# A change to a kernel

A Trainium2 kernel in raw Bass. Each change is traced through the code before it is run; then its result is given, and at the end why.

## The inputs

The reference program's inputs, by name, type and shape:

~~~text
x: float32 [8, 256, 512]
ctx_2048: float32 [8, 256, 512]
L0_xattn_Wh: float32 [4, 128, 128]
L0_xattn_wg_w: float32 [512, 512]
L0_xattn_wo_w: float32 [512, 512]
L0_xattn_gn_gamma: float32 [512]
L0_xattn_gn_beta: float32 [512]
L0_ffn_w1: float32 [1408, 512]
L0_ffn_w2: float32 [512, 1408]
L0_ffn_w3: float32 [1408, 512]
L1_xattn_Wi: float32 [1536, 16]
L1_xattn_bi: float32 [16]
L1_xattn_Wf: float32 [1536, 16]
L1_xattn_bf: float32 [16]
L1_xattn_ln_scale: float32 [512]
L1_ffn_norm_w: float32 [512]
L1_ffn_gate_w: float32 [32, 512]
L1_ffn_w13: float32 [32, 512, 512]
L1_ffn_w2: float32 [32, 256, 512]
L1_ffn_shared_gate_w: float32 [512, 256]
L1_ffn_shared_up_w: float32 [512, 256]
L1_ffn_shared_down_w: float32 [256, 512]
~~~

## The kernel

This version passes the check below. Parts that the changes do not touch are left out, as marked.

~~~python
from contextlib import ExitStack, contextmanager
import numpy as np
import concourse.bass as bass
from concourse import mybir
ALU = mybir.AluOpType
ACT = mybir.ActivationFunctionType
AX = mybir.AxisListType
F32 = mybir.dt.float32
BF16 = mybir.dt.bfloat16
I32 = mybir.dt.int32
U32 = mybir.dt.uint32
ds = bass.ds
P = 128
B, S, D = 8, 256, 512
# ... lines 15 to 32 left out
NE, TOPK, FI = 32, 4, 256
CAP = 2 * T * TOPK // NE
RT = CAP // P
KI = FI // P
ROUTES = NE * RT
# ... lines 38 to 50 left out
        before = self.n
# ... lines 52 to 69 left out
    before = (r[:, None] < r[None, :]).astype(np.float32)
# ... lines 71 to 151 left out
def retention(nc, st, sem, sbuf, psum, a, x, x_rows, ctx_rows, ident, powers, tern, w_mean, raw, upto):
# ... lines 153 to 178 left out
    with ExitStack() as sa:
# ... lines 180 to 198 left out
        xn_ready, xt_ps, ct_ps, xt_sb, ct_sb = (sem(n) for n in ("xn_ready", "xt_ps", "ct_ps", "xt_sb", "ct_sb"))
# ... lines 200 to 271 left out
        def _(act):
            def batch(b):
                for c in range(CB):
                    act.wait_ge(xt_ps, 2 * b + c + 1)
# ... lines 276 to 290 left out
        def _(pe):
# ... lines 292 to 309 left out
            def batch(b, i, u, first=False):
                for c in range(CB):
# ... lines 312 to 314 left out
                    turn(ring[2 * c], xn[:, c, :], xt_ps)
# ... lines 316 to 673 left out
def mlstm(nc, st, sem, sbuf, psum, scratch_dram, a, x, ctx_rows, ident, powers, upto):
# ... lines 675 to 682 left out
    with ExitStack() as sa:
# ... lines 684 to 695 left out
        dve_step, xn_ready, xt_ps, ct_ps, xt_sb, ct_sb, g_ps, g_sb = (
            sem("m_" + n) for n in ("dve_step", "xn_ready", "xt_ps", "ct_ps", "xt_sb", "ct_sb", "g_ps", "g_sb"))
# ... lines 698 to 733 left out
        def _(dve):
# ... lines 735 to 738 left out
            def normalise(b):
                norm.stats(steps, [x[:, ds(CB * b + c, 1), :] for c in range(CB)], LN_EPS)
                dve.wait_ge(norm.rstd_ready, b + 1)
                if not isinstance(b, int) or b:
                    dve.wait_ge(xt_ps, 2 * b)
# ... lines 744 to 765 left out
        def _(act):
            def batch(b, u, i):
                if not isinstance(i, int) or i:
                    act.wait_ge(stored[u], 64 * i)
                for c in range(CB):
                    act.wait_ge(xt_ps, 2 * b + c + 1)
# ... lines 772 to 782 left out
        def _(pe):
            def batch(b, u, i, first=False):
                for c in range(CB):
# ... lines 786 to 790 left out
                    last.then_inc(xt_ps, 1)
# ... lines 792 to 860 left out
    with ExitStack() as sh:
# ... lines 862 to 914 left out
        def _(pool):
# ... lines 916 to 943 left out
            pool.sem_inc(x_added, OPEN_X)
# ... lines 945 to 951 left out
        def _(act):
# ... lines 953 to 970 left out
            act.sem_inc(d_ready, OPEN_D)
            act.sem_inc(h_sb, OPEN_H)
# ... lines 973 to 984 left out
        def _(pe):
# ... lines 986 to 1005 left out
            pe.sem_inc(pv_ps, OPEN_PV)
# ... lines 1007 to 1015 left out
        def _(dve):
# ... lines 1017 to 1042 left out
            dve.sem_inc(c_ready, OPEN_C)
            dve.sem_inc(h_read, OPEN_R)
# ... lines 1045 to 1053 left out
def experts(nc, st, sem, sbuf, psum, scratch_dram, eo_d, a, x, ident, powers, out):
    r_d = scratch_dram("r_d", [T, D])
    logits = sbuf(st, "logits", [P, NT, NE])
    route = sbuf(st, "route", [P, ROUTES], I32)
    slot = sbuf(st, "slot", [P, NT * TOPK], I32)
    wk = sbuf(st, "wk", [P, NT, TOPK])
    unit_tile = sbuf(st, "unit_tile", [P, ROUTES + 2], I32)
    unit_ends = sbuf(st, "unit_ends", [P, NE], I32)
# ... lines 1062 to 1071 left out
    with ExitStack() as sa:
# ... lines 1073 to 1093 left out
        (e_in, w_in, gwt_ps, gwt_sb, dve_step, xl_ready, base_ready, ms_ready, me_ready, rr_ready, r_ready, r_free,
         r_ps, rt_sb, l_ps, l_sb, g_ps, u_ps, sil_ready, av_ready, d_ps, added) = (
            sem("e_" + n) for n in ("in", "w_in", "gwt_ps", "gwt_sb", "dve_step", "xl_ready", "base_ready", "ms_ready",
                                    "me_ready", "rr_ready", "r_ready", "r_free", "r_ps", "rt_sb", "l_ps", "l_sb",
                                    "g_ps", "u_ps", "sil_ready", "av_ready", "d_ps", "added"))
        r_out = [sem(f"e_r_out{u}") for u in range(2)]
        OPEN = 2
        block = sa.enter_context(nc.Block())
        @block.sync
        def _(sp):
# ... lines 1104 to 1112 left out
            sp.sem_inc(r_free, OPEN)
            with sp.Fori(0, B // 2) as i:
                for u in range(2):
# ... lines 1116 to 1119 left out
                    sp.sem_inc(r_free, 1)
        @block.gpsimd
        def _(pool):
            pool.sem_inc(base_ready, OPEN)
# ... lines 1124 to 1131 left out
        def _(dve):
            steps = Steps(dve, dve_step)
            dve.sem_inc(av_ready, OPEN)
# ... lines 1135 to 1137 left out
            def prepare(b, u):
                norm.stats(steps, [x[:, ds(CB * b + c, 1), :] for c in range(CB)], LN_EPS)
                dve.wait_ge(norm.rstd_ready, b + 1)
                dve.wait_ge(base_ready, OPEN + b)
# ... lines 1142 to 1149 left out
                dve.wait_ge(r_ps, OPEN + b - 1)
# ... lines 1151 to 1153 left out
            def finish(b):
# ... lines 1155 to 1159 left out
                dve.wait_ge(d_ps, OPEN + b)
                nc.vector.tensor_tensor(av[:], gsil[:], ubank[:], ALU.mult).then_inc(av_ready, 1)
                dve.wait_ge(d_ps, OPEN + b + 1)
                dve.wait_ge(base_ready, OPEN + b + 1)
# ... lines 1164 to 1168 left out
            dve.sem_inc(added, 1)
            dve.sem_inc(l_sb, 1)
# ... lines 1171 to 1178 left out
        def _(act):
# ... lines 1180 to 1184 left out
            def silu(b):
                act.wait_ge(r_ps, OPEN + b + 1)
# ... lines 1187 to 1190 left out
                act.wait_ge(av_ready, OPEN + b)
# ... lines 1192 to 1198 left out
        def _(pe):
# ... lines 1200 to 1203 left out
            pe.sem_inc(r_ps, OPEN)
            pe.sem_inc(d_ps, OPEN)
            pe.wait_ge(gwt_sb, 1)
            pe.wait_ge(w_in, 48)
            def batch(b, u):
# ... lines 1209 to 1226 left out
                pe.wait_ge(av_ready, OPEN + b + 1)
# ... lines 1228 to 1236 left out
    with ExitStack() as sr:
# ... lines 1238 to 1292 left out
        def _(pe):
            pe.sem_inc(hot_used, 2)
# ... lines 1295 to 1309 left out
        def _(dve):
# ... lines 1311 to 1323 left out
                steps.did(nc.vector.tensor_tensor(oh[:, k], iota[:, 0:NE].unsqueeze(1).to_broadcast([P, NT, NE]),
                                                  ef[:, :, k:k + 1].to_broadcast([P, NT, NE]), ALU.is_equal))
            steps.settle()
            steps.then(nc.vector.tensor_tensor(mask[:], oh[:, 0], oh[:, 1], ALU.add))
            steps.then(nc.vector.tensor_tensor(mask[:], mask[:], oh[:, 2], ALU.add))
            nc.vector.tensor_tensor(maskb[:].rearrange("p (t n) -> p t n", n=NE), mask[:], oh[:, 3], ALU.add).then_inc(mask_ready, 1)
            steps.then(nc.vector.memset(offs[:, 0, :], 0.0))
            dve.wait_ge(ex_ready, 1)
            steps.then(nc.vector.tensor_reduce(es[:], ex[:], AX.X, ALU.add))
            steps.then(nc.vector.reciprocal(es[:], es[:]))
            steps.did(nc.vector.tensor_tensor(wk[:], ex[:], es[:].unsqueeze(2).to_broadcast([P, NT, TOPK]), ALU.mult))
            dve.wait_ge(ranked, 1)
            for t in range(NT - 1):
                steps.then(nc.vector.tensor_tensor(offs[:, t + 1, :], offs[:, t, :], cnt_bank[:, t * NE:(t + 1) * NE], ALU.add))
            steps.then(nc.vector.tensor_tensor(tiles[:], offs[:, NT - 1, :], cnt_bank[:, (NT - 1) * NE:NT * NE], ALU.add))
            steps.then(nc.vector.tensor_scalar(tiles[:], tiles[:], float(CAP), 1.0, ALU.min, ALU.max))
            steps.then(nc.vector.tensor_copy(tiles_i[:], tiles[:]))
            steps.then(nc.vector.tensor_scalar(tiles_i[:], tiles_i[:], P - 1, None, ALU.add))
            steps.then(nc.vector.tensor_scalar(tiles_i[:], tiles_i[:], P.bit_length() - 1, None, ALU.arith_shift_right))
            steps.then(nc.vector.tensor_copy(tiles[:], tiles_i[:]))
            steps.did(nc.vector.tensor_scalar(unit[:], tok[:, 0:1], float(T), None, ALU.add))
            steps.then(nc.vector.tensor_tensor_scan(ends[:], tiles[:], offs[:, 0, :], 0.0, ALU.add, ALU.add))
            steps.did(nc.vector.tensor_copy(unit_ends[:], ends[:]))
            steps.did(nc.vector.tensor_scalar(past[:], ends[:], unit[:], None, ALU.is_le))
            steps.then(nc.vector.tensor_scalar(tiles[:], tiles[:], -1.0, float(RT), ALU.mult, ALU.add))
            steps.did(nc.vector.tensor_scalar(rounds[:], unit_ends[:, NE - 1:NE], 1, None, ALU.add))
            steps.then(nc.vector.tensor_tensor(past[:], past[:], tiles[:], ALU.mult))
            steps.did(nc.vector.tensor_scalar(rounds[:], rounds[:], 1, None, ALU.arith_shift_right))
            steps.then(nc.vector.tensor_reduce(utile[:], past[:], AX.X, ALU.add))
            steps.then(nc.vector.tensor_scalar(utile[:], utile[:], unit[:], float(ROUTES - 1), ALU.add, ALU.min))
            nc.vector.tensor_copy(utile_w[:], utile[:].to_broadcast([P, P])).then_inc(mask_ready, 1)
            steps.did(nc.vector.memset(fill[:], float(ROUTES - 1)))
            steps.then(nc.vector.tensor_tensor(pos[:], offs[:], rank_bank[:].rearrange("p (t n) -> p t n", n=NE), ALU.add))
            for k in range(TOPK):
                steps.did(nc.vector.tensor_tensor(prod[:, k], oh[:, k], pos[:], ALU.mult))
            steps.settle()
            for k in range(TOPK):
                steps.did(nc.vector.tensor_reduce(pk[:, :, k], prod[:, k], AX.X, ALU.add))
            steps.settle()
            flat = lambda v: v[:].rearrange("p t k -> p (t k)")
            steps.did(nc.vector.tensor_copy(pi[:], pk[:]))
            steps.did(nc.vector.tensor_scalar(sf[:], flat(pk), float(CAP - 1), None, ALU.min))
            steps.then(nc.vector.tensor_scalar(inb[:], flat(pk), float(CAP), None, ALU.is_lt))
            steps.did(nc.vector.tensor_scalar(li[:], pi[:], P - 1, None, ALU.bitwise_and))
            steps.then(nc.vector.tensor_scalar(bi[:], pi[:], P.bit_length() - 1, None, ALU.arith_shift_right))
            steps.did(nc.vector.tensor_copy(lo[:], flat(li)))
            steps.did(nc.vector.scalar_tensor_tensor(slot[:], flat(ef), float(CAP), sf[:], ALU.mult, ALU.add))
            steps.then(nc.vector.tensor_copy(hi[:], flat(bi)))
            steps.then(nc.vector.scalar_tensor_tensor(hi[:], flat(ef), float(RT), hi[:], ALU.mult, ALU.add))
            steps.then(nc.vector.scalar_tensor_tensor(hi[:], hi[:], 1.0, inb[:], ALU.add, ALU.mult))
            steps.then(nc.vector.tensor_scalar(hi[:], hi[:], -1.0, None, ALU.add))
            with dve.Fori(0, NT // 2) as i:
                for u in range(2):
                    t = 2 * i + u
                    dve.wait_ge(hot_used, t + 1)
                    for k in range(TOPK):
                        c = ds(TOPK * t + k, 1)
                        nc.vector.tensor_scalar(ohlo[:, u, k, :], iota, lo[:, c], None, ALU.is_equal)
                        last = nc.vector.tensor_scalar(ohhi[:, u, k, :], iota, hi[:, c], tok[:, ds(t, 1)],
                                                       ALU.is_equal, ALU.mult)
                    last.then_inc(hot_ready, 1)
            dve.wait_ge(tile_ps, 1)
            steps.did(nc.vector.tensor_copy(unit_tile[:, 0:ROUTES], tile_bank[:]))
            steps.did(nc.vector.tensor_copy(unit_tile[:, ROUTES:], fill[:]))
            dve.wait_ge(hot_used, 2 + NT)
            steps.then(nc.vector.tensor_scalar(route[:], tab[:], float(T), None, ALU.add))
    with ExitStack() as se:
        ix = [sbuf(se, f"x_ix{s}", [P, 1], I32) for s in range(2)]
        xg = [sbuf(se, f"x_g{s}", [P, D]) for s in range(2)]
        xt = [sbuf(se, f"x_t{s}", [P, KD, P]) for s in range(2)]
        gs = [sbuf(se, f"x_gs{s}", [P, FI]) for s in range(2)]
        av = [sbuf(se, f"x_av{s}", [P, FI]) for s in range(2)]
        avt = [sbuf(se, f"x_avt{s}", [P, KI, P]) for s in range(2)]
        eo = [sbuf(se, f"x_eo{s}", [P, D]) for s in range(2)]
        xbank = [psum(se, f"x_xb{s}", [P, D]) for s in range(2)]
        hbank = [psum(se, f"x_h{s}", [P, 2 * FI]) for s in range(2)]
        abank = [psum(se, f"x_ab{s}", [P, FI]) for s in range(2)]
        obank = [psum(se, f"x_o{s}", [P, D]) for s in range(2)]
        got = [sem(f"x_got{s}") for s in range(2)]
        eo_out = [sem(f"x_out{s}") for s in range(2)]
# ... lines 1404 to 1409 stand in the diff
        def tile_of(eng, j):
            return eng.value_load(unit_tile[0:1, ds(j, 1)], min_val=0, max_val=ROUTES - 1)
        @block.gpsimd
        def _(pool):
            for s in range(2):
                nc.gpsimd.memset(xg[s][:], 0.0).then_inc(fills, 1)
            pool.wait_ge(fills, 2)
            n = count(pool)
# ... lines 1418 to 1426 stand in the diff
                        in_offset=bass.IndirectOffsetOnAxis(ap=ix[s][:], axis=0),
                        bounds_check=T - 1, oob_is_err=False).then_inc(got[s], 16)
        @block.sync
        def _(sp):
            def arrived(i, u):
                sp.wait_ge(w13_in[u], 16 * i + 16)
                sp.wait_ge(w2_in[u], 16 * i + 16)
                sp.sem_inc(w_ready, 1)
            arrived(0, 0)
            with sp.Fori(0, NE // 2 - 1) as i:
# ... lines 1437 to 1443 stand in the diff
        @block.tensor
        def _(pe):
            def turn(i, s):
                pe.wait_ge(got[s], 16 * i + 16)
                for k in range(KD):
                    last = nc.tensor.transpose(xbank[s][:, k * P:(k + 1) * P], xg[s][:, k * P:(k + 1) * P], ident[:])
                last.then_inc(xt_ps, 1)
            def up(i, s):
                e = tile_of(pe, 2 * i + s) // RT
                pe.wait_ge(w_ready, e + 1)
                pe.wait_ge(xt_sb, 2 * i + s + 1)
                for k in range(KD):
                    last = nc.tensor.matmul(hbank[s][:], xt[s][:, k, :], w13[:, ds(e % 2, 1), k, :],
                                            start=k == 0, stop=k == KD - 1)
# ... lines 1458 to 1476 stand in the diff
            n = count(pe)
            with pe.Fori(0, n) as i:
                half = [up(i, 0), up(i, 1)]
                turn_act(i, 0)
                turn(i + 1, 0)
                turn(i + 1, 1)
                down(i, 0, half[0], between=lambda: turn_act(i, 1))
                down(i, 1, half[1])
# ... lines 1485 to 1522 stand in the diff
                gated(1)
                turned_act(1)
    with ExitStack() as sc:
        sx = [sbuf(sc, f"c_sx{u}", [P, TOPK], I32) for u in range(2)]
        rows = [sbuf(sc, f"c_rows{u}", [P, TOPK, D]) for u in range(2)]
        y = sbuf(sc, "c_y", [P, 2, D])
        got = [sem(f"c_got{u}") for u in range(2)]
        y_out = [sem(f"c_out{u}") for u in range(2)]
        sx_ready, dve_step, y_ready, y_free = (sem("c_" + n) for n in ("sx_ready", "dve_step", "y_ready", "y_free"))
        out_rows = out.rearrange("b (c p) d -> p (b c) d", p=P)
        block = sc.enter_context(nc.Block())
        @block.gpsimd
        def _(pool):
            with pool.Fori(0, NT // 2) as i:
                for u in range(2):
                    t = 2 * i + u
                    pool.wait_ge(y_ready, t + 1)
                    nc.gpsimd.tensor_copy(sx[u][:], slot[:, ds(TOPK * t, TOPK)]).then_inc(sx_ready, 1)
                    pool.wait_ge(sx_ready, t + 1)
                    nc.gpsimd.tensor_tensor(carry[:, u:u + 1], powers[:, 0:1], powers[:, 0:1], ALU.mult)
                    for k in range(TOPK):
                        nc.gpsimd.indirect_dma_start(
                            out=rows[u][:, k, :], out_offset=None, in_=eo_d,
                            in_offset=bass.IndirectOffsetOnAxis(ap=sx[u][:, k:k + 1], axis=0),
                            bounds_check=NE * CAP - 1, oob_is_err=False).then_inc(got[u], 16)
        @block.vector
        def _(dve):
            steps = Steps(dve, dve_step)
            dve.sem_inc(y_ready, 2)
            with steps.loop(0, NT // 2, 2 * (TOPK - 1)) as i:
                for u in range(2):
                    t = 2 * i + u
                    dve.wait_ge(got[u], 16 * TOPK * (i + 1))
                    dve.wait_ge(y_free, t + 1)
                    for k in range(TOPK):
                        ins = nc.vector.scalar_tensor_tensor(
                            y[:, u], rows[u][:, k, :], wk[:].rearrange("p t k -> p (t k)")[:, ds(TOPK * t + k, 1)],
                            x[:, ds(t, 1), :].rearrange("p o d -> p (o d)") if k == 0 else y[:, u], ALU.mult, ALU.add)
                        if k < TOPK - 1:
                            steps.then(ins)
                        else:
                            ins.then_inc(y_ready, 1)
        @block.sync
        def _(sp):
            sp.sem_inc(y_free, 2)
            with sp.Fori(0, NT // 2) as i:
                for u in range(2):
                    t = 2 * i + u
                    sp.wait_ge(y_ready, 2 + t + 1)
                    sp.dma_start(out_rows[:, ds(t, 1), :].rearrange("p o d -> p (o d)"), y[:, u]).then_inc(y_out[u], 16)
                    sp.wait_ge(y_out[u], 16 * i + 16)
                    sp.sem_inc(y_free, 1)
_INS = ["x", "ctx_2048", "L0_xattn_Wh", "L0_xattn_wg_w", "L0_xattn_wo_w", "L0_xattn_gn_gamma", "L0_xattn_gn_beta",
        "L0_ffn_w1", "L0_ffn_w2", "L0_ffn_w3", "L1_xattn_Wi", "L1_xattn_bi", "L1_xattn_Wf", "L1_xattn_bf",
        "L1_xattn_ln_scale", "L1_ffn_norm_w", "L1_ffn_gate_w", "L1_ffn_w13", "L1_ffn_w2", "L1_ffn_shared_gate_w",
        "L1_ffn_shared_up_w", "L1_ffn_shared_down_w"]
def kernel(**inputs):
    import concourse.bacc as bacc
    from concourse.bass_utils import run_bass_kernel_spmd
    nc = bacc.Bacc("TRN2", target_bir_lowering=False, num_devices=1)
    arrays = {f"in_{n}": np.ascontiguousarray(inputs[n]) for n in _INS}
    arrays["in_consts"] = shape_constants()
    a = {n[3:]: nc.dram_tensor(n, v.shape, mybir.dt.from_np(v.dtype), kind="ExternalInput").ap()
         for n, v in arrays.items()}
    out = nc.dram_tensor("out_x", (B, S, D), F32, kind="ExternalOutput").ap()
    program(nc, a, out)
    r = run_bass_kernel_spmd(nc, [arrays], core_ids=[0])
    return r.results[0]["out_x"]
~~~

## The check

Each version is built for the chip and then run in the instruction-level simulator with its race detector on. The run must end, and the outputs must be finite and agree with the reference within bounds. A version can fail by a data race, a semaphore race, a deadlock, NaN or inf, wrong values, a read of memory that it has not written, or a refusal by the build. The simulator fills memory that was never written with NaN and refuses most reads of bytes that still belong to an earlier tile.

## Change 1, to the kernel above

~~~diff
--- before.py
+++ after.py
@@ -1404,6 +1404,7 @@
         fills, ix_ready, w_ready, xt_ps, xt_sb, h_ps, gs_ready, av_ready, at_ps, at_sb, eo_ps, eo_sb = (
             sem("x_" + n) for n in ("fills", "ix_ready", "w_ready", "xt_ps", "xt_sb", "h_ps", "gs_ready", "av_ready",
                                     "at_ps", "at_sb", "eo_ps", "eo_sb"))
+        OPEN = 2
         block = se.enter_context(nc.Block())
         def count(eng):
             return eng.value_load(rounds[0:1, 0:1], min_val=1, max_val=ROUTES // 2)
@@ -1418,9 +1419,9 @@
             with pool.Fori(0, n + 1) as i:
                 for s in range(2):
                     j = 2 * i + s
+                    pool.wait_ge(xt_ps, OPEN + j - 1)
                     nc.gpsimd.tensor_copy(ix[s][:], route[:, ds(tile_of(pool, j), 1)]).then_inc(ix_ready, 1)
                     pool.wait_ge(ix_ready, j + 1)
-                    pool.wait_ge(xt_ps, j)
                     nc.gpsimd.tensor_tensor(carry[:, s:s + 1], powers[:, 0:1], powers[:, 0:1], ALU.mult)
                     nc.gpsimd.indirect_dma_start(
                         out=xg[s][:], out_offset=None, in_=r_d,
@@ -1437,7 +1438,7 @@
                 for u in range(2):
                     e = 2 * i + u
                     arrived(i + u, 1 - u)
-                    sp.wait_ge(eo_ps, sp.value_load(unit_ends[0:1, ds(e, 1)], min_val=0, max_val=ROUTES))
+                    sp.wait_ge(eo_ps, OPEN + sp.value_load(unit_ends[0:1, ds(e, 1)], min_val=0, max_val=ROUTES))
                     load_w13(sp, e + 2, u)
                     load_w2(sp, e + 2, u)
             arrived(NE // 2 - 1, 1)
@@ -1458,19 +1459,21 @@
                 last.then_inc(h_ps, 1)
                 return e % 2
             def turn_act(i, s):
-                pe.wait_ge(av_ready, 2 * i + s + 1)
+                pe.wait_ge(av_ready, OPEN + 2 * i + s + 1)
                 for f in range(KI):
                     last = nc.tensor.transpose(abank[s][:, f * P:(f + 1) * P], av[s][:, f * P:(f + 1) * P], ident[:])
                 last.then_inc(at_ps, 1)
             def down(i, s, half, between=None):
                 pe.wait_ge(at_sb, 2 * i + s + 1)
-                pe.wait_ge(eo_sb, 2 * i + s)
+                pe.wait_ge(eo_sb, OPEN + 2 * i + s - 1)
                 for f in range(KI):
                     last = nc.tensor.matmul(obank[s][:], avt[s][:, f, :], w2[:, ds(half, 1), f, :],
                                             start=f == 0, stop=f == KI - 1)
                     if between and f == 0:
                         between()
                 last.then_inc(eo_ps, 1)
+            for opened in (xt_ps, at_ps, eo_ps):
+                pe.sem_inc(opened, OPEN)
             pe.wait_ge(fills, 2)
             turn(0, 0)
             turn(0, 1)
@@ -1485,38 +1488,42 @@
         @block.scalar
         def _(act):
             def turned(i, s):
-                act.wait_ge(xt_ps, 2 * i + s + 1)
+                act.wait_ge(xt_ps, OPEN + 2 * i + s + 1)
                 nc.scalar.copy(xt[s][:], xbank[s][:].rearrange("p (k n) -> p k n", n=P)).then_inc(xt_sb, 1)
+            act.sem_inc(eo_sb, OPEN)
+            for s in range(2):
+                act.sem_inc(eo_out[s], 16)
             turned(0, 0)
             turned(0, 1)
             n = count(act)
             with act.Fori(0, n) as i:
                 for s in range(2):
                     act.wait_ge(h_ps, 2 * i + s + 1)
-                    act.wait_ge(av_ready, 2 * i + s)
+                    act.wait_ge(av_ready, OPEN + 2 * i + s - 1)
                     nc.scalar.activation(gs[s][:], hbank[s][:, 0:FI], ACT.Silu).then_inc(gs_ready, 1)
                 for s in range(2):
                     turned(i + 1, s)
                 for s in range(2):
-                    act.wait_ge(eo_ps, 2 * i + s + 1)
-                    act.wait_ge(eo_out[s], 16 * i)
+                    act.wait_ge(eo_ps, OPEN + 2 * i + s + 1)
+                    act.wait_ge(eo_out[s], 16 * i + 16)
                     nc.scalar.copy(eo[s][:], obank[s][:]).then_inc(eo_sb, 1)
-                    act.wait_ge(eo_sb, 2 * i + s + 1)
+                    act.wait_ge(eo_sb, OPEN + 2 * i + s + 1)
                     act.dma_start(eo_d[ds(P * tile_of(act, 2 * i + s), P), :], eo[s][:]).then_inc(eo_out[s], 16)
             for s in range(2):
-                act.wait_ge(eo_out[s], 16 * n)
+                act.wait_ge(eo_out[s], 16 * n + 16)
                 nc.scalar.copy(eo[s][:, 0:1], xt[s][:, 0, 0:1])
         @block.vector
         def _(dve):
+            dve.sem_inc(av_ready, OPEN)
             n = count(dve)
             with dve.Fori(0, n) as i:
                 def gated(s):
                     dve.wait_ge(gs_ready, 2 * i + s + 1)
-                    dve.wait_ge(at_ps, 2 * i + s)
+                    dve.wait_ge(at_ps, OPEN + 2 * i + s - 1)
                     nc.vector.tensor_tensor(av[s][:], gs[s][:], hbank[s][:, FI:2 * FI], ALU.mult).then_inc(av_ready, 1)
                 def turned_act(s):
-                    dve.wait_ge(at_ps, 2 * i + s + 1)
-                    dve.wait_ge(eo_ps, 2 * i + s)
+                    dve.wait_ge(at_ps, OPEN + 2 * i + s + 1)
+                    dve.wait_ge(eo_ps, OPEN + 2 * i + s - 1)
                     nc.vector.tensor_copy(avt[s][:], abank[s][:].rearrange("p (f n) -> p f n", n=P)).then_inc(at_sb, 1)
                 gated(0)
                 turned_act(0)
~~~

### Trace

1. Hunks in order.
 - `OPEN = 2` is added in the `se` scope.
 - Pool: the `xt_ps` wait moves ahead of the `ix[s]` copy and changes from `j` to `OPEN + j - 1`. It touches `ix`, `xg`, `carry`, `got`.
 - SP: the `eo_ps` wait gains `OPEN`; it guards the `w13` and `w2` reloads.
 - PE: the `turn_act` wait on `av_ready` gains `OPEN`; the `down` wait on `eo_sb` becomes `OPEN + 2i + s - 1`; `xt_ps`, `at_ps`, `eo_ps` are opened by 2. Banks `abank`, `obank`.
 - ACT: opens `eo_sb` by 2 and each `eo_out[s]` by 16; waits on `xt_ps`, `av_ready`, `eo_ps`, `eo_out`, `eo_sb` are shifted. Buffers `xt`, `gs`, `eo`.
 - DVE: opens `av_ready` by 2; waits on `at_ps` and `eo_ps` are shifted. Buffers `av`, `avt`.

2. Is every waiter of an opened semaphore shifted? `xt_ps`: pool and `turned`, both shifted. `at_ps`: `gated` and `turned_act`, both. `eo_ps`: SP, ACT, `turned_act`, all three. `eo_sb`: `down` and ACT before its DMA, both. `av_ready`: `turn_act` and ACT before Silu, both. `eo_out`: the loop wait and the tail wait, both. The unopened `xt_sb`, `h_ps`, `gs_ready`, `at_sb`, `ix_ready`, `w_ready` keep their old counts. No waiter is left behind.

3. Pool, `pool.wait_ge(xt_ps, OPEN + j - 1)`. After turn number t, `xt_ps` is 2 + t + 1. j = 0 waits for 1 and j = 1 for 2, both met by the opening. j = 2 waits for 3, which is turn 0 complete, the last reader of `xg[0]`. j = 7 waits for 8, which is turn 5 complete, the last reader of `xg[1]`. The old count `j` demanded turn j - 1 as well, so two gathers can now be in flight. They use different `xg[s]`, `ix[s]` and `got[s]`. The Trainium skill's DMA page warns that two flights sharing one semaphore can fill each other's count; here each slot has its own.

4. Does the copy into `ix[s]` overwrite indices that gather j - 2 still reads? Turn j - 2 begins with `pe.wait_ge(got[s], 16 * i + 16)`, so `xt_ps` at 2 + j - 1 implies that gather landed. With the wait now ahead of the copy, the indices are free. The reader still has `pool.wait_ge(ix_ready, j + 1)` after the copy. The `carry` column written at j - 2 preceded the `ix` copy of job j on Pool, so `pool.wait_ge(ix_ready, j + 1)`, which stands before the new `carry` write, covers it.

5. Does the pool run out? With n rounds its last j is 2n + 1, waiting for 2n + 2, which is turn 2n - 1. PE does turns 0 and 1 before the loop and `turn(i + 1, ...)` up to number 2n + 1. For n = 1: gathers 2 and 3 wait for 3 and 4, which turns 0 and 1 give. No cycle.

6. `xbank` and `xt`. `turned` waits for OPEN + 2i + s + 1, exactly turn 2i + s. `turn(i + 1, s)` follows both `up` calls, which wait for `xt_sb` up to 2i + 2, so the earlier ACT reads of both `xbank` tiles have ended. `turned(i + 1, s)` overwrites `xt` after ACT has waited `h_ps` for 2i + 2, so the matmuls reading `xt` are complete.

7. Silu: `act.wait_ge(av_ready, OPEN + 2 * i + s - 1)`. After gated number g, `av_ready` is 2 + g + 1. For i = 0 the waits are 1 and 2, met by the opening. For i = 3, s = 1 the count is 8, gated number 5, the previous reader of `gs[1]`. The removed strictness lets Silu on `hbank[1]` overlap `gated(0)` reading `hbank[0]`. Is that a bank conflict? Each `hbank` is [128, 512] fp32, 2 KiB, one whole bank, so different banks. Within one bank `gated` waits `gs_ready`, so ACT has left it.

8. Can `up(i + 1, s)` hit `hbank[s]` early? PE passes `turn_act(i, 0)` and `turn_act(i, 1)`, waiting `av_ready` for 2 + 2i + 1 and 2 + 2i + 2, so both DVE reads are finished, and through `gs_ready` both Silu reads.

9. `gated`: `at_ps` of OPEN + 2i + s - 1 is turn_act number 2(i - 1) + s, the reader of old `av[s]`. i = 2, s = 0 gives 5, turn_act number 2. Correct.

10. `turned_act`: `at_ps` of OPEN + 2i + s + 1 is its own transpose. `eo_ps` of OPEN + 2i + s - 1 is down number 2(i - 1) + s, the last reader of `avt[s]`. The old count made `turned_act(1)` wait for `down(i, 0)`; now DVE may read `abank[1]` while PE issues the f = 1 matmul of that `down` into `obank[0]`. `obank` takes a full 2 KiB. The `abank` tiles are 1 KiB each and could share a bank with each other; the psum helper is left out. Even so, `turn_act(i, 1)` sits inside `down(i, 0)`, after `at_sb` of 2i + 1 shows DVE done with `abank[0]`, and `turn_act(i + 1, 0)` follows `down(i, 1)` with its `at_sb` wait of 2i + 2. No concurrent use of the pair. The four preceding tiles are whole banks, so no `abank` half would reach into an `obank` bank either.

11. `down`: `eo_sb` of OPEN + 2i + s - 1 is ACT copy 2(i - 1) + s, the previous reader of `obank[s]`. `down(i, 1)` may overlap the copy from `obank[0]`: another bank. ACT's copy waits `eo_ps` at OPEN + 2i + s + 1, its own result.

12. `eo_out`. Opening gives 16; i = 0 waits 16, i = 1 waits 32 (store 0 complete), the tail waits 16n + 16 (n stores). Only one store per slot is in flight, since the next copy waits for the previous store, so partial completion counts cannot mix. The DMA page's table asks that a DMA semaphore be 0 at first DMA use; here it is 16 at that point. Does this break the count? The same page describes each completion as relative increments adding up to 16, and the sequencer's opening precedes every store on the same ACT stream, so 32 still means that the store landed. The Trainium skill does not say that a nonzero start is refused; this stays a residual risk.

13. Opening order: each opener is the engine that later produces or issues on that semaphore, and the opening comes first in its stream, before any attached increment. Threshold 1 is jumped by +2; a greater-or-equal wait accepts this. No wait of 3 or more can be met by the opening alone.

14. SP: `OPEN + unit_ends[e]`. If `unit_ends[0]` is 3, the wait is 5, which is downs 0 to 2 complete. Final `eo_ps` is 2 + 2n with n = ceil(units / 2), so every end is reached. `OPEN +` a loaded value is the same kind of expression arithmetic as `16 * n`. With ROUTES = 128, counts stay near 130, and `eo_out` near 1040.

15. Weighing: every loosened wait names exactly the previous user of its slot, and every shift matches its opening. The riskiest new access is the second concurrent gather into `xg[s]`, closed by `pool.wait_ge(xt_ps, OPEN + j - 1)` together with the `got[s]` wait in `turn`. What remains is the opening of a DMA semaphore by an engine. The forecast is a pass.

Verdict before the run: it passes the check (chance of passing: 83 in 100).

### Result

The version passed the check.

## Why change 1 passed

A near version failed with a data race:

~~~text
RaceCondition: Single-core race (core 0)
WRITE(x_ix0) without proper synchronization with prior op READ(x_ix0) that updates x_got0 to 16, but this WRITE only waited on x_got0 >= 0.
Prior Instruction I-4118 :  PL DMACopy out=[dt.float32@x_g0_set:[[512, 128], [1, 512]]] in=[dt.float32@r_d_set:[[512, 2048], [1, 512]], dt.int32@x_ix0_set:[[1, 128], [1, 1]], R[Pool_val_2047_4116]] queue=qPoolDynamic mode=Copy oob_is_err=False cce_op=AluOpType.bypass single_packet=False ant_dge_precooked=False  update:S[x_got0]+=16
Current Instruction I-4106 :  PL TensorCopy out=[dt.int32@x_ix0_set:[[1, 128], [1, 1]]] in=[dt.int32@route_set:R[Pool_tmp_4109][[128, 128], [1, 1]]]  update:S[x_ix_ready]++1
~~~

From that version to this one:

~~~diff
--- before.py
+++ after.py
@@ -1420,7 +1420,7 @@
                 for s in range(2):
                     j = 2 * i + s
+                    pool.wait_ge(xt_ps, OPEN + j - 1)
                     nc.gpsimd.tensor_copy(ix[s][:], route[:, ds(tile_of(pool, j), 1)]).then_inc(ix_ready, 1)
                     pool.wait_ge(ix_ready, j + 1)
-                    pool.wait_ge(xt_ps, OPEN + j - 1)
                     nc.gpsimd.tensor_tensor(carry[:, s:s + 1], powers[:, 0:1], powers[:, 0:1], ALU.mult)
                     nc.gpsimd.indirect_dma_start(
~~~

The easiest break was in Pool's reuse of `ix[s]`. The copy for job j overwrites the indices that gather j - 2 reads.

After turn t, `xt_ps` stands at 2 + t + 1. `pool.wait_ge(xt_ps, OPEN + j - 1)` therefore means that turn j - 2 is complete, and that turn began with `pe.wait_ge(got[s], 16 * i + 16)`, so gather j - 2 had landed. In this version the wait stands before the copy.

The near version had it after the copy. At j = 2 the last wait passed was that of j = 1, `xt_ps` at 2, which the opening alone meets. The copy into `x_ix0` was then unordered with the first gather. The message says so: WRITE of `x_ix0` against a READ that updates `x_got0` to 16, with the write having waited only for `x_got0 >= 0`.

The original kernel also had its wait after the copy, but with count `j`. The wait of the previous job, j - 1, already proved turn j - 2 complete, and so protected the copy. Lowering the demand by one turn removed that cover, and moving the wait restores it.

The deciding rule is that an overwrite must be ordered after the gather's read completes. It comes from the message; the counts come from the code.

The trace in hindsight. The forecast was right. Step 4 decided it: it asked whether the copy overwrites indices still being read, and closed this with the moved wait and the `got[s]` wait in `turn`. That copy and that gather are the two accesses in the near version's message. Steps 3 and 5 give the matching counts. No step that decides the result is false. The last sentence of step 13 holds only for the semaphores opened by 2: the opening of `eo_out` to 16 alone meets its first wait of 16, as step 12 itself says.

The result settles, for the checker only, step 12's doubt about opening `eo_out` to 16. The Trainium skill's DMA page asks that a DMA semaphore "must be 0 at first DMA use"; a chip with this opening is not run. Step 10's remark on the order of the PSUM tiles rested on the left-out allocator, and step 14's ROUTES = 128 on the left-out `T`, though the message's 2048 rows of `r_d` fit it.

To carry over. When a slot-reuse wait is loosened by one turn, check every write that stood before it: the previous trip's stricter wait may have been what protected that write, and if so the loosened wait, or something else that orders the write, must come ahead of it.
